# A change to a kernel

A Trainium2 kernel in raw Bass. Each change is traced through the code before it is run; then its result is given, and at the end why.

## The inputs

From the reference program:

~~~python
kernel_name = 'mk_seq_preln_d2_jaxref_r8_2fbc88'
~~~

The reference program's inputs, by name, type and shape:

~~~text
L0_attn_hidden_states: float32 [2, 1024, 256]
L0_attn_in_proj_w: float32 [256, 1288]
L0_attn_conv_w: float32 [768, 4]
L0_attn_conv_b: float32 [768]
L0_attn_dt_bias: float32 [8]
L0_attn_A_log: float32 [8]
L0_attn_D: float32 [8]
L0_attn_norm_w: float32 [512]
L0_attn_out_proj_w: float32 [512, 256]
L0_attn_ln1_w: float32 [256]
L0_attn_ln2_w: float32 [256]
L0_attn_gate_w: float32 [256, 1024]
L0_attn_up_w: float32 [256, 1024]
L0_attn_down_w: float32 [1024, 256]
L0_ffn_lut: float32 [16]
L0_ffn_gate_idx: int32 [688, 256]
L0_ffn_up_idx: int32 [688, 256]
L0_ffn_down_idx: int32 [256, 688]
L1_attn_W_Q: float32 [16, 256, 128]
L1_attn_W_K: float32 [16, 256, 128]
L1_attn_W_V: float32 [16, 256, 128]
L1_attn_W_O: float32 [16, 128, 256]
L1_attn_b_Q: float32 [16, 128]
L1_attn_b_K: float32 [16, 128]
L1_attn_b_V: float32 [16, 128]
L1_attn_b_O: float32 [256]
L1_ffn_router_weight: float32 [8, 256]
L1_ffn_router_bias: float32 [8]
L1_ffn_gate_up_proj: float32 [8, 256, 512]
L1_ffn_gate_up_proj_bias: float32 [8, 512]
L1_ffn_down_proj: float32 [8, 256, 256]
L1_ffn_down_proj_bias: float32 [8, 256]
~~~

## The kernel

This version passes the check below. Parts that the changes do not touch are left out, as marked.

~~~python
from contextlib import ExitStack
import concourse.bass as bass
from concourse import mybir
F32 = mybir.dt.float32
F32R = mybir.dt.float32r
BF16 = mybir.dt.bfloat16
I32 = mybir.dt.int32
U8 = mybir.dt.uint8
ALU = mybir.AluOpType
ACT = mybir.ActivationFunctionType
AX_X = mybir.AxisListType.X
P = 128
BATCH, SEQ, D = 2, 1024, 256
KD = D // P
TILES = BATCH * SEQ // P
# ... lines 16 to 19 left out
INNER, XB, STATE, HEAD, HEADS = 512, 128, 64, 64, 8
# ... lines 21 to 23 left out
TAPS = 4
CHUNKS = SEQ // P
# ... lines 26 to 30 left out
SCORE_SCALE = float(AE) ** -0.5
MASKED = -1.0e30
QT = SEQ // P
EXPERTS, EI = 8, 256
ALPHA, LIMIT = 1.702, 7.0
SLOT_BLOCKS = 2 * QT + EXPERTS - 1
# ... lines 37 to 47 left out
def shared_memory(nc, mem):
# ... lines 49 to 53 left out
    with ExitStack() as early:
        s.plain_hi = early.enter_context(nc.sbuf_tensor("plain_hi", [P, KD, TILES * P], F32))
        s.plain_lo = early.enter_context(nc.sbuf_tensor("plain_lo", [P, KD, TILES * P], F32))
# ... lines 57 to 59 left out
    s.ident = mem.enter_context(nc.sbuf_tensor("ident", [P, P], F32))
    s.upper = mem.enter_context(nc.sbuf_tensor("upper", [P, P], F32))
    s.ones = mem.enter_context(nc.sbuf_tensor("ones", [P, P], F32))
# ... lines 63 to 67 left out
def constants(s):
    def gpsimd(pool):
        pool.memset(s.ident[:, :], 0.0).then_inc(s.consts_ready, 1)
        pool.memset(s.upper[:, :], 1.0).then_inc(s.consts_ready, 1)
        pool.memset(s.ones[:, :], 1.0).then_inc(s.consts_ready, 1)
# ... lines 73 to 79 left out
def norm_stage(nc, sems, mem, s, name, signals, first, source, mode, weight=None, keep=None, slots=1, rows=None):
# ... lines 81 to 86 left out
    def rows_of(i, t):
        if i < GROUPS:
            return normal[:, t, :]
        b, g = divmod(i % GROUPS, GROUPS // BATCH)
# ... lines 91 to 161 left out
    def high_step(act, i, bank=0):
        for k in range(KD):
            act.wait_ge(turned, KD * (first + i) + k + 1)
            act.activation(s.act_hi[:, k, tokens(i)], s.psum[:, bank + k, :], ACT.Copy,
                           scale=1.0 if weight is None else weight[:, k:k + 1]).then_inc(hi_ready, 1)
# ... lines 167 to 179 left out
    def high_half(act, i, k, bank):
        act.wait_ge(turned, KD * (first + i) + k + 1)
        act.activation(s.act_hi[:, k, tokens(i)], s.psum[:, bank, :], ACT.Copy,
                       scale=1.0 if weight is None else weight[:, k:k + 1]).then_inc(hi_ready, 1)
# ... lines 184 to 218 left out
def gated_stages(nc, sems, mem, s, runs, last_norms, residual, x_loaded, table):
    def sem(what):
        return sems.enter_context(nc.semaphore(f"gated_{what}"))
# ... lines 222 to 239 left out
    def tensor(pe):
# ... lines 241 to 255 left out
        def down(n):
# ... lines 257 to 264 left out
            for t in range(TG):
                out = s.psum[:, 4 + t // 2, (t % 2) * D:(t % 2 + 1) * D]
                h_hi_t, h_lo_t = (x[:, n % RING, t * P:(t + 1) * P] for x in (h_hi, h_lo))
                w_hi, w_lo = (x[:, f, :] for x in run["down"])
                pe.matmul(out, h_hi_t, w_hi, start=f == 0 and t % 2 == 0, stop=False, skip_group_check=True)
                pe.matmul(out, h_hi_t, w_lo, start=False, stop=False, skip_group_check=True)
                last = pe.matmul(out, h_lo_t, w_hi, start=False, stop=final, skip_group_check=True)
# ... lines 272 to 287 left out
    def scalar(act, split_next):
        for n, (r, i, f) in enumerate(positions):
            act.wait_ge(products, n + 1)
            act.activation(th[:, n % 2, :], s.psum[:, 2 * (n % 2), :], ACT.Tanh, scale=0.5).then_inc(tanh_ready, 1)
# ... lines 292 to 295 left out
            act.activation(h_hi[:, n % RING, :], hidden[:, n % 2, :], ACT.Copy).then_inc(hi_ready, 1)
# ... lines 297 to 366 left out
def split_weights(nc, sems, name, loaded, jobs):
    hi_ready = sems.enter_context(nc.semaphore(f"{name}_weights_hi"))
    split_ready = sems.enter_context(nc.semaphore(f"{name}_weights_split"))
    def scalar(act):
        act.wait_ge(*loaded)
        for raw, hi, _ in jobs:
            act.activation(hi, raw, ACT.Copy).then_inc(hi_ready, 1)
# ... lines 374 to 379 left out
def table_stage(nc, sems, mem, s, table, table_loaded, gate_idx, up_idx, down_idx, gate_t, up_t, down_t):
    def sem(what):
        return sems.enter_context(nc.semaphore(f"table_{what}"))
# ... lines 383 to 390 left out
    steps = mem.enter_context(nc.sbuf_tensor("table_steps", [P, LUT_SIZE // 2], F32))
    idx = mem.enter_context(nc.sbuf_tensor("table_idx", [P, WIDTH], I32))
# ... lines 393 to 485 left out
    def scalar_grow(act, n):
        for p, at in enumerate(START):
            if n in (at + 1, at + 2):
# ... lines 489 to 497 left out
                for j in range(half * HALF_LEAVES, (half + 1) * HALF_LEAVES):
                    last = act.activation(leaves[0:rows, leaf(p, j), 0:width], bits[0:rows, p % 2, 0, 0:width], ACT.Identity,
                                          scale=steps[0:rows, j:j + 1], bias=table[0:rows, 2 * j:2 * j + 1])
                last.then_inc(leaves_ready, 1)
    def scalar_high(act, n):
        for p, at in enumerate(START):
            if n == at + 5:
                act.wait_ge(turned, p + 1)
                act.wait_ge(zeroed, PADS)
                for rows, first, blocks, step, size, out in pieces[p]["evac"]:
                    act.activation(out[0], turned_view(first, blocks, step, size, rows), ACT.Copy).then_inc(hi_ready, 1)
# ... lines 509 to 533 left out
def mamba_stage(nc, sems, mem, s, w, dma, u, ff, norm_next):
    def sem(what):
        return sems.enter_context(nc.semaphore(f"mamba_{what}"))
    def sb(what, shape, dt=F32):
        return mem.enter_context(nc.sbuf_tensor(f"mamba_{what}", shape, dt))
# ... lines 539 to 546 left out
    QUADS, ROWS = 4, 32
# ... lines 548 to 552 left out
    low_row, own_row, own_low = sb("low_row", [P, 1]), sb("own_row", [P, HEADS]), sb("own_low", [P, HEADS])
# ... lines 554 to 576 left out
    def sequence_steps(last):
        steps = []
        for c in range(CHUNKS + 2):
# ... lines 580 to 584 left out
            parts = [[("A", c, None)] if c < CHUNKS else [],
                     ([("B", c - 1, None)] if 1 <= c <= CHUNKS else []) + ([("C", c - 2, None)] if c >= 2 else []),
                     ([("A_end", c, None)] if c < CHUNKS else []) + ([("C_end", c - 2, None)] if c >= 2 else [])]
            for place, part in enumerate(parts):
# ... lines 589 to 603 left out
    def sequences(engine, step, start=None):
        for e in with_banks(first_steps):
            step(0, *e)
        with engine.Fori(0, BATCH - 1) as b:
# ... lines 608 to 611 left out
        if start:
            start(BATCH - 1)
        for e in with_banks(sequence_steps(True)):
            step(BATCH - 1, *e)
    def prep_vector(dve):
# ... lines 617 to 620 left out
        own = s.ident[:, :].rearrange("p (a r) -> p r a", r=ROWS)
        dve.tensor_reduce(own_row[:, :], own[:, 0:HEADS, :], AX_X, ALU.add)
        dve.tensor_reduce(own_low[:, :], own[:, HEADS:2 * HEADS, :], AX_X, ALU.add)
        dve.drain()
        dve.tensor_tensor(own_row[:, :], own_row[:, :], own_low[:, :], ALU.add)
        dve.tensor_reduce(low_row[:, :], own_low[:, :], AX_X, ALU.add)
        dve.drain()
        dve.tensor_scalar(low_row[:, :], low_row[:, :], -1.0, None, ALU.mult)
# ... lines 629 to 640 left out
        dve.tensor_tensor(v[:, :, :], product, w["dt_bias"][:, :].unsqueeze(1).to_broadcast([P, TILES, HEADS]),
# ... lines 642 to 660 left out
        dve.tensor_tensor(step_da[:, :, :, :], step_dt[:, :, :].unsqueeze(2).to_broadcast(copies),
                          w["A_log"][:, :].unsqueeze(1).unsqueeze(2).to_broadcast(copies), ALU.mult).then_inc(done["dt_done"], 1)
# ... lines 663 to 666 left out
        dve.scalar_tensor_tensor(cum_rows[:, :, :].rearrange("p n q -> p (n q)"), cum_hi.bitcast(F32), low_row[:, 0:1],
                                 s.psum[:, 2, :], ALU.mult, ALU.add).then_inc(done["cum_done"], 1)
    cum_hi = decay[:, 0, 0:TILES // QUADS, :].rearrange("p n q -> p (n q)").bitcast(F32R)
    dt_rows = zs[0:HEADS, :, :, :].rearrange("p a m q -> p (a m q)")[:, 0:BATCH * SEQ]
    dt_v, dt_e, dt_t, dt_l, dt_r = (mixed[:, 0, n, :].rearrange("p (t h) -> p t h", h=HEADS) for n in range(5))
    step_da = mixed[:, 1, 0:ROWS // HEADS, :].rearrange("p a (b k h) -> p (a b) k h", k=ROWS // HEADS, h=HEADS)
    def prep_scalar(act):
# ... lines 674 to 676 left out
        for g in range(GROUPS):
            act.wait_ge(done["dt_rows"], g + 1)
            act.activation(dt_rows[:, g * GROUP:(g + 1) * GROUP], s.psum[0:HEADS, 2 + g, :], ACT.Copy).then_inc(done["dt_copied"], 1)
# ... lines 680 to 682 left out
        act.activation(dt_e[:, :, :], dt_e[:, :, :], ACT.Exp, scale=-1.0).then_inc(done["dt_exp"], 1)
# ... lines 684 to 686 left out
        act.activation(cum_hi, s.psum[:, 2, :], ACT.Copy).then_inc(done["cum_hi"], 1)
# ... lines 688 to 712 left out
    def tensor(pe):
# ... lines 714 to 721 left out
        def step(b, e, bank, old):
# ... lines 723 to 741 left out
            elif kind == "A":
# ... lines 743 to 751 left out
                for k in range(2):
                    last = pe.matmul(s.psum[:, k, :], s.ones[quad, :].bitcast(F32R),
# ... lines 754 to 763 left out
                for k in range(2):
                    last = pe.matmul(s.psum[:, k, :].rearrange("p (r q) -> p r q", r=REP), ident_b[:, :],
                                     mask[:, :].unsqueeze(1).to_broadcast([P, REP, P]), start=False, stop=True,
# ... lines 767 to 794 left out
            elif kind == "C":
# ... lines 796 to 800 left out
                for m in range(Z_BLOCKS):
                    last = pe.matmul(bank[:, D:D + 1], squares[:, m, :], s.ones[:, 0:1], start=m == 0,
# ... lines 803 to 807 left out
    def scalar(act):
        prep_scalar(act)
        def step(b, e, bank, old):
# ... lines 811 to 813 left out
            if kind == "project":
# ... lines 815 to 817 left out
                if what == "conv":
                    act.wait_ge(done["conv_sum"], PER["conv"] * b + max(0, at + 1 - XBC_BLOCKS))
                    act.activation(conv_in[:, m, TAPS - 1:], bank, ACT.Copy)
                    act.wait_ge(done["conv_done"], PER["conv"] * b + max(0, at - 2))
                    act.activation(conv_sum[:, at % 3, :], bank, ACT.Identity, bias=w["conv_b"][:, m:m + 1],
                                   scale=w["conv_w"][:, m, TAPS - 1:TAPS]).then_inc(done["evacuated"], 1)
# ... lines 824 to 827 left out
                else:
                    act.wait_ge(done["gate_done"], PER["z"] * b + max(0, at - 1))
                    act.activation(gate_th[:, at % 2, :], bank, ACT.Tanh, scale=0.5).then_inc(done["gate_tanh"], 1)
            elif kind == "A":
                act.wait_ge(done["turned"], n + 1)
                act.wait_ge(done["state_ready"], 1 + CHUNKS * b + max(0, c - 1))
                act.activation(xb_tok[:, c % 2, :, :].rearrange("p k q -> p (k q)"), s.psum[:, 4, 0:2 * P],
                               ACT.Copy).then_inc(done["xb_copied"], 1)
# ... lines 836 to 842 left out
                for h in range(HEADS):
                    last = act.activation(decay[:, c % 2, h, :], s.psum[:, h // REP, h % REP * P:(h % REP + 1) * P],
                                          ACT.Exp, bias=minus_cum[:, tile, h:h + 1])
                last.then_inc(done["leaves"], 1)
            elif kind == "B":
                act.wait_ge(done["gated"], n + 1)
                act.wait_ge(done["out_ready"], n)
                act.activation(gated_hi[:, :, :], gated[:, :, :], ACT.Copy).then_inc(done["gated_hi"], 1)
                act.activation(squares[:, :, :], gated[:, :, :], ACT.Square).then_inc(done["squares"], 1)
            elif kind == "feed":
                act.wait_ge(*ff["down_loaded"])
                rows = slice(2 * m, 2 * m + 2)
                act.activation(ff["down"][0][:, rows, :], ff["down_raw"][:, rows, :], ACT.Copy).then_inc(ff["down_hi"], 1)
# ... lines 856 to 863 left out
    def vector(dve):
# ... lines 865 to 869 left out
        def step(b, e, bank, old):
# ... lines 871 to 906 left out
            elif kind == "B":
                dve.wait_ge(done["y_ready"], n + 1)
                if c < CHUNKS - 1:
                    dve.tensor_tensor(state[:, :, :], state[:, :, :],
                                      row_exp[:, c % 2, :, P - 1:P].to_broadcast([P, REP, HEAD]), ALU.mult)
# ... lines 912 to 944 left out
    def gpsimd(pool):
# ... lines 946 to 974 left out
        def chunk(b, c):
# ... lines 976 to 982 left out
            if c + 1 < CHUNKS and (c + 1) % QUADS == 0:
                pool.wait_ge(done["rows_ready"], 1 + n + 1)
                pool.tensor_tensor(steps[:, :, :],
                                   cum_rows[:, bass.ds(CHUNKS // QUADS * b + (c + 1) // QUADS, 1), :].to_broadcast([P, HEADS, P]),
                                   own_row[:, :].unsqueeze(2).to_broadcast([P, HEADS, P]),
                                   ALU.mult).then_inc(done["steps"], 1)
            if 0 <= c < CHUNKS:
# ... lines 990 to 992 left out
                pool.tensor_tensor(end_decay[:, :].unsqueeze(2), decay[:, c % 2, :, P - 1:P], step_dt[:, tile, :].unsqueeze(2),
                                   ALU.mult)
                pool.drain()
                pool.tensor_tensor(xdt_decayed[:, :, :].rearrange("p (g r) d -> p g r d", g=2),
                                   xb_tok[:, c % 2, 0, :].rearrange("p (g d) -> p g d", g=2).unsqueeze(2).to_broadcast([P, 2, REP, HEAD]),
                                   end_decay[:, :].rearrange("p (g r) -> p g r", g=2).unsqueeze(3).to_broadcast([P, 2, REP, HEAD]),
# ... lines 999 to 1006 left out
            if 0 <= c < CHUNKS:
                pool.tensor_tensor(skip[:, :, :], xbc[:, par, 0, q].unsqueeze(1).to_broadcast([P, REP, P]),
                                   w["D"][:, :].unsqueeze(2).to_broadcast([P, REP, P]), ALU.mult).then_inc(done["skip_ready"], 1)
        with pool.Fori(0, BATCH - 1) as b:
            for c in range(-1, CHUNKS + 2):
                chunk(b, c)
        for c in range(-1, CHUNKS + 2):
            chunk(BATCH - 1, c)
# ... lines 1015 to 1020 left out
    return dict(vector=vector, scalar=scalar, gpsimd=gpsimd, tensor=tensor, done=(done["out_done"], TILES), prep=(done["prep"], 1),
                projections_done=(done["projected"], BATCH * GB * IP), conv_done=(done["conv_done"], BATCH * PER["conv"]))
# ... lines 1023 to 1031 left out
def attention_stage(nc, sems, mem, s, a, before, norm, routing, bias):
    def sem(what):
        return sems.enter_context(nc.semaphore(f"attn_{what}"))
    def sb(what, shape, dt=F32):
        return mem.enter_context(nc.sbuf_tensor(f"attn_{what}", shape, dt))
# ... lines 1037 to 1049 left out
    w_hi, w_split = sem("w_hi"), sem("w_split")
# ... lines 1051 to 1172 left out
    sections = [{kind: section(kind, b) for kind in kinds} for b in range(BATCH)]
    def sections_of(engine, handle):
        counts = Counts()
        for b in range(BATCH):
# ... lines 1177 to 1209 left out
    def bias_of(e, i, kind):
        if e["what"] == "gather":
            return bias[:, V, bass.ds(i * 2 + e["h"], 1)]
        return bias[:, e["m"], bass.ds(i * 2 + e["h"] + (0 if kind == "first" else 2), 1)]
# ... lines 1214 to 1236 left out
    def sync_early(sp):
        load_qkv_of(sp, 0)
        with nc.allow_non_contiguous_dma(reason="biases, one element for each partition"):
            for n, name in enumerate("QKV"):
                sp.dma_start(bias[:, n, :], a[f"L1_attn_b_{name}"].rearrange("h e -> e h")).then_inc(small_loaded, 16)
        sp.dma_start(b_out[:, :], a["L1_attn_b_O"].partition_broadcast(P)).then_inc(small_loaded, 16)
    def split_early(engine, f):
# ... lines 1244 to 1247 left out
        if engine is nc.scalar:
            if m == Q:
                engine.wait_ge(qkv_loaded, 16 * QKV_LOADS)
            engine.activation(hi, raw, ACT.Copy).then_inc(w_hi, 1)
        else:
            engine.wait_ge(w_hi, m + 1)
            engine.tensor_tensor(lo, raw, hi.bitcast(F32), ALU.subtract).then_inc(w_split, 1)
    def sync(sp):
# ... lines 1256 to 1263 left out
        for b in range(BATCH):
# ... lines 1265 to 1375 left out
    def scalar(act):
# ... lines 1377 to 1379 left out
        def handle(e, counts, b, kind, i):
            what = e["what"]
            if what == "split" and not (b == 0 and kind == "first"):
# ... lines 1383 to 1388 left out
                act.activation(hi, raw, ACT.Copy).then_inc(w_hi, 1)
# ... lines 1390 to 1397 left out
            elif what in ("project", "values", "turn", "moe_turn"):
# ... lines 1399 to 1401 left out
                if what == "project":
                    act.sem_inc(s.wait_over, 1)
                    act.activation(destination(e)[0], work_view(e), ACT.Identity, bias=bias_of(e, i, kind)).then_inc(work_hi, 1)
                else:
                    act.activation(destination(e)[0], work_view(e), ACT.Copy).then_inc(work_hi, 1)
            elif what == "norm" and e["step"] == "turn":
                norm["high"](act, norm_group(e, b))
            elif what == "exp":
                act.wait_ge(max_ready, counts.at("tile", e["tile"] + 1))
                act.activation(probs_view(e), probs_view(e), ACT.Exp, bias=stat(neg_max, e), scale=-1.0,
                               accum_out=stat(sums, e)).then_inc(exp_done, 1)
            elif what == "gather":
                act.wait_ge(summed, 3 + counts.at("pt", group_end(e)))
                act.wait_ge(z_done, 1 + counts.at("z", e["z"]))
                if b == 0 and kind == "start":
                    act.wait_ge(routing.zeroed, 16 * BATCH)
                act.sem_inc(s.wait_over, 1)
                act.activation(z_raw[:, :], s.psum[:, 7, :], ACT.Identity, bias=bias_of(e, i, kind)).then_inc(z_read, 1)
                act.wait_ge(z_read, 1 + counts.at("z", e["z"] + 1))
                act.activation(z[0][:, e["h"], e["g"] * GROUP:(e["g"] + 1) * GROUP], z_raw[:, :], ACT.Copy).then_inc(z_hi, 1)
# ... lines 1422 to 1424 left out
    def vector(dve):
# ... lines 1426 to 1428 left out
        def add_bias(b):
            dve.drain()
            x = s.x[:, b * QT:(b + 1) * QT, :]
            dve.tensor_tensor(x, x, b_out[:, :].unsqueeze(1).to_broadcast([P, QT, D]), ALU.add)
# ... lines 1433 to 1493 left out
    def gpsimd(pool):
# ... lines 1495 to 1501 left out
        def handle(e, counts, b, kind, i):
            if e["what"] == "moe_router":
                routing.split_router_gpsimd(pool)
            elif e["what"] == "moe_scatter":
                choice, part = divmod(e["m"], 4)
                if part == 0:
                    routing.tag_rows(pool, 0, choice)
                for t in (2 * part, 2 * part + 1):
                    routing.scatter(pool, 0, choice, t)
            elif e["what"] == "moe_weights":
                routing.weights.low_gu(pool, e["m"])
            if e["what"] == "split" and not (b == 0 and kind == "first"):
                raw, hi, lo = raw_and_split(e["m"])
                pool.wait_ge(w_hi, counts.at("w", e["w"] + 1))
                pool.tensor_tensor(lo, raw, hi.bitcast(F32), ALU.subtract).then_inc(w_split, 1)
            elif e["what"] == "norm" and e["step"] == "stats":
                norm["roots"](pool, norm_group(e, b))
            elif e["what"] == "invert":
                pool.wait_ge(inverse_ready, counts.at("tile", e["tile"] + 1))
                pool.sem_inc(s.wait_over, 1)
                pool.tensor_scalar(probs_view(e), probs_view(e), stat(inverse, e), 1.0, ALU.mult,
                                   ALU.mult).then_inc(probs_ready, 1)
        sections_of(pool, handle)
    total = {c: sum(sections[b][kind][1][c] * (PAIRS - 2 if kind == "body" else 1) for b in range(BATCH) for kind in kinds)
             for c in ("work", "tile")}
    events, n = sections[BATCH - 1]["last"]
    passed = [e for e in events if e["what"] == "turn"][3 * TG + 2]["work"]
    return dict(sync=sync, sync_early=sync_early, split_early=split_early, tensor=tensor, scalar=scalar, vector=vector, gpsimd=gpsimd,
                done=(work_done, total["work"]), scores_read=(max_ready, total["tile"]),
                tail=(work_ready, total["work"] - n["work"] + passed + 1))
ROW = D + 2
class Routing:
    pass
def moe_routing(nc, sems, mem, s):
    def sem(what):
        return sems.enter_context(nc.semaphore(f"moe_{what}"))
    def sb(what, shape, dt=F32):
        return mem.enter_context(nc.sbuf_tensor(f"moe_{what}", shape, dt))
    r = Routing()
    TB, J, COPIES = QT, SLOT_BLOCKS, 2 * EXPERTS
    r.rows = [sb("rows_0", [P, TB, ROW])]
    r.slots_x = [nc.dram_tensor(f"moe_slots_x_{b}", (J * P, ROW), F32).ap() for b in range(BATCH)]
# ... lines 1544 to 1561 stand in the diff
    r.scattered = [sem(f"scattered_{b}") for b in range(BATCH)]
    r.w_hi, r.w_split_dve = sem("w_hi"), sem("w_split_dve")
    PLACED, CHOSEN = 3, 2
    r.PLACED, SMALL = PLACED, KD + 1
    tile3, turned3 = [P, TB, EXPERTS], [P, EXPERTS, TB]
    n_picks = TB * EXPERTS
    def scratch(b, k, at, words=n_picks):
        return s.plain_hi[:, k, b * SEQ + at * n_picks:b * SEQ + at * n_picks + words]
    def picks(b, at):
        return scratch(b, at // TB, at % TB).rearrange("p (t e) -> p t e", e=EXPERTS)
    def by_expert(b, at):
        return scratch(b, at // TB, at % TB).rearrange("p (e t) -> p e t", t=TB)
    LOGITS, WORK, FIRST, SECOND, CHOICE, SCAN, _, TOTALS, UPTO, PLACE, COMPARED, PAST = range(12)
    def logit_rows(b, g):
        at = b * SEQ + g * GROUP
        return s.plain_lo[0:EXPERTS, 0, at:at + GROUP]
    bias_raw = s.plain_lo[0:COPIES, 1, 0:2 * EI + D]
    def load_small(sp, a):
        with nc.allow_non_contiguous_dma(reason="router weights by partition"):
            for c in range(KD):
                sp.dma_start(router_raw[:, c, :], a["L1_ffn_router_weight"][:, c * P:(c + 1) * P].rearrange("e p -> p e")
                             ).then_inc(r.small_loaded, 16)
        sp.dma_start(router_b[:, :], a["L1_ffn_router_bias"].partition_broadcast(P)).then_inc(r.small_loaded, 16)
    def fill_slots(sp, zeros):
        sp.wait_ge(r.zeros_ready, 2)
        for b in range(BATCH):
            sp.dma_start(r.slots_x[b].rearrange("(j p) d -> p j d", p=P),
                         zeros[:, 0:ROW].unsqueeze(1).to_broadcast([P, J, ROW])).then_inc(r.zeroed, 16)
    def zeros_gpsimd(pool, zeros):
        pool.memset(zeros[:, 0:ROW], 0.0).then_inc(r.zeros_ready, 1)
        pool.wait_ge(r.zeros_ready, 1)
        pool.iota(zeros[:, D:D + 1].bitcast(I32), pattern=[[0, 1]], base=0, channel_multiplier=1).then_inc(r.zeros_ready, 1)
    def load_bias(sp, a):
        for half in range(2):
            part = slice(half * EXPERTS, (half + 1) * EXPERTS)
            sp.dma_start(bias_raw[part, 0:2 * EI], a["L1_ffn_gate_up_proj_bias"]).then_inc(r.bias_loaded, 16)
            sp.dma_start(bias_raw[part, 2 * EI:], a["L1_ffn_down_proj_bias"]).then_inc(r.bias_loaded, 16)
    def consts_gpsimd(pool):
        pool.iota(count_i[:, :], pattern=[[1, J]], base=0, channel_multiplier=0).then_inc(r.consts_made, 1)
        pool.iota(lane_i[:, :], pattern=[[0, 1]], base=0, channel_multiplier=1).then_inc(r.consts_made, 1)
        pool.iota(token_i[:, :, :], pattern=[[SEQ, 2], [P, TB]], base=P, channel_multiplier=1).then_inc(r.consts_made, 1)
        pool.memset(restart[:, :, :], 1.0).then_inc(r.consts_made, 1)
        pool.wait_ge(r.consts_made, 4)
        pool.memset(restart[:, :, 0:1], 0.0).then_inc(r.consts_made, 1)
    def consts_vector(dve):
        dve.tensor_tensor(strict[:, :], s.upper[:, :], s.ident[:, :], ALU.subtract)
        dve.tensor_reduce(low_row[:, :], s.ident[0:COPIES, EXPERTS:COPIES], AX_X, ALU.add)
        dve.wait_ge(r.consts_made, 5)
        dve.tensor_copy(count[:, :], count_i[:, :])
        dve.tensor_copy(lane[:, :], lane_i[:, :])
        dve.drain()
        dve.tensor_scalar(low_row[:, :], low_row[:, :], -1.0, None, ALU.mult)
        dve.tensor_scalar(thresholds[:, :], count[:, 0:TB], float(P), None, ALU.mult)
# ... lines 1615 to 1621 stand in the diff
        act.activation(router[0][:, :, :], router_raw[:, :, :], ACT.Copy).then_inc(r.router_hi, 1)
    def split_router_gpsimd(pool):
        pool.wait_ge(r.router_hi, 1)
        pool.tensor_tensor(router[1][:, :, :], router_raw[:, :, :], router[0][:, :, :].bitcast(F32),
# ... lines 1626 to 1635 stand in the diff
        pe.wait_ge(r.router_split, 1)
        for c in range(KD):
            last = three_passes(pe, out[0:EXPERTS, :], pair_at(router, slice(None), c),
                                pair_at(s.act, slice(None), c, slice(at, at + GROUP)), c == 0, c == KD - 1)
        return last
    def turn_logits(pe, b, out):
        for t in range(TB):
            last = pe.transpose(out[:, t * EXPERTS:(t + 1) * EXPERTS], logit_rows(b, t // TG)[:, t % TG * P:(t % TG + 1) * P],
                                s.ident[0:EXPERTS, 0:EXPERTS])
        return last
    def ranks(pe, b, out):
        pe.wait_ge(r.chosen, CHOSEN * b + 1)
        pe.matmul(out[:, 0:n_picks], strict[:, :], scratch(b, 0, CHOICE), start=True, stop=True)
        return pe.matmul(out[:, n_picks:2 * n_picks], s.ones[:, :], scratch(b, 0, CHOICE), start=True, stop=True)
    def take_rows(dve, b, g, view):
        return dve.tensor_copy(logit_rows(b, g), view[0:EXPERTS, :])
    def take_logits(dve, b, view):
        return dve.tensor_tensor(picks(b, LOGITS), view[:, 0:n_picks].rearrange("p (t e) -> p t e", e=EXPERTS),
                                 router_b[:, :].unsqueeze(1).to_broadcast(tile3), ALU.add)
    def first_of(dve, b, values, top, out):
        order, found = first_is_more[:, :].unsqueeze(1).to_broadcast(tile3), picks(b, SCAN)
        dve.tensor_reduce(top[:, :], values, AX_X, ALU.max)
        dve.drain()
        dve.tensor_tensor(found, values, top[:, :].unsqueeze(2).to_broadcast(tile3), ALU.is_equal)
        dve.drain()
        dve.tensor_tensor(found, found, order, ALU.mult)
        dve.drain()
        dve.tensor_reduce(ratio[:, :], found, AX_X, ALU.max)
        dve.drain()
        dve.tensor_tensor(out, order, ratio[:, :].unsqueeze(2).to_broadcast(tile3), ALU.is_equal)
        dve.drain()
    def choose_first(dve, b):
        dve.drain()
        first_of(dve, b, picks(b, LOGITS), best[0], picks(b, FIRST))
    def choose_second(dve, b):
        dve.scalar_tensor_tensor(picks(b, WORK), picks(b, FIRST), MASKED, picks(b, LOGITS), ALU.mult, ALU.add)
        dve.drain()
        first_of(dve, b, picks(b, WORK), best[1], picks(b, SECOND))
        dve.tensor_tensor(picks(b, CHOICE), picks(b, FIRST), picks(b, SECOND), ALU.add).then_inc(r.chosen, 1)
        dve.tensor_tensor(ratio[:, :], best[1][:, :], best[0][:, :], ALU.subtract).then_inc(r.chosen, 1)
# ... lines 1676 to 1678 left out
    def take_ranks(dve, b, view):
        dve.tensor_copy(by_expert(b, TOTALS), view[:, n_picks:2 * n_picks].rearrange("p (t e) -> p e t", e=EXPERTS))
        return dve.tensor_copy(by_expert(b, PLACE), view[:, 0:n_picks].rearrange("p (t e) -> p e t", e=EXPERTS))
    def count_blocks(dve, b):
        place, upto, compared = by_expert(b, PLACE), by_expert(b, UPTO), by_expert(b, COMPARED)
        dve.drain()
        dve.tensor_tensor_scan(scratch(b, UPTO // TB, UPTO % TB), restart[:, :, :].rearrange("p e t -> p (e t)"),
                               scratch(b, TOTALS // TB, TOTALS % TB), 0.0, ALU.mult, ALU.add)
        dve.drain()
        dve.tensor_tensor(compared, upto[:, :, TB - 1:TB].to_broadcast(turned3), thresholds[:, :].unsqueeze(1).to_broadcast(turned3),
                          ALU.is_gt)
        dve.tensor_tensor(place, place, upto, ALU.add)
        dve.drain()
        dve.tensor_reduce(blocks[:, :], compared, AX_X, ALU.add)
        dve.tensor_tensor(place, place, by_expert(b, TOTALS), ALU.subtract)
        dve.drain()
        dve.tensor_tensor_scan(blocks_upto[:, :], s.ones[:, 0:EXPERTS], blocks[:, :], 0.0, ALU.mult, ALU.add)
        dve.drain()
        dve.tensor_tensor(base[:, :], blocks_upto[:, :], blocks[:, :], ALU.subtract)
        dve.drain()
    def place_rows(dve, b):
        place = by_expert(b, PLACE)
        by_tile = place.rearrange("p e t -> p t e")
        dve.scalar_tensor_tensor(place, base[:, :].unsqueeze(2).to_broadcast(turned3), float(P), place, ALU.mult, ALU.add)
        dve.drain()
        dve.tensor_tensor(picks(b, FIRST), picks(b, FIRST), by_tile, ALU.mult)
        dve.tensor_tensor(picks(b, SECOND), picks(b, SECOND), by_tile, ALU.mult)
        dve.drain()
        dve.tensor_reduce(position[:, 0, :], picks(b, FIRST), AX_X, ALU.add)
        dve.tensor_reduce(position[:, 1, :], picks(b, SECOND), AX_X, ALU.add)
        dve.drain()
        dve.tensor_copy(slot_i[:, b, :, :], position[:, :, :]).then_inc(r.placed, 1)
    def weigh(dve, b):
        tiles = slice(b * TB, (b + 1) * TB)
        dve.wait_ge(r.ratio_ready, b + 1)
        dve.tensor_scalar(best[0][:, :], ratio[:, :], 1.0, None, ALU.add)
        dve.drain()
        dve.reciprocal(weight[:, 0, tiles], best[0][:, :])
        dve.drain()
        dve.tensor_tensor(weight[:, 1, tiles], ratio[:, :], weight[:, 0, tiles], ALU.mult).then_inc(r.placed, 1)
    def find_experts(dve, b):
        full = [P, J, EXPERTS]
        past = scratch(b, PAST // TB, PAST % TB, J * EXPERTS).rearrange("p (j e) -> p j e", e=EXPERTS)
        dve.tensor_tensor(past, count[:, :].unsqueeze(2).to_broadcast(full), blocks_upto[:, :].unsqueeze(1).to_broadcast(full),
                          ALU.is_ge)
        dve.drain()
        dve.tensor_reduce(expert_f[:, :], past, AX_X, ALU.add)
# ... lines 1726 to 1732 stand in the diff
            pool.wait_ge(r.placed, PLACED * b + 2)
            if b == 0:
                pool.wait_ge(r.zeroed, 16 * BATCH)
        else:
            pool.wait_ge(r.scattered[b], 16 * TB)
        rows = r.rows[b]
        pool.tensor_copy(rows[:, :, D:D + 1].bitcast(I32), token_i[:, c, :].unsqueeze(2))
        pool.tensor_copy(rows[:, :, D + 1:D + 2], weight[:, c, b * TB:(b + 1) * TB].unsqueeze(2))
        pool.drain()
    def scatter(pool, b, c, t):
        pool.indirect_dma_start(r.slots_x[b][:, :], bass.IndirectOffsetOnAxis(ap=slot_i[:, b, c, t:t + 1], axis=0),
                                r.rows[b][:, t, :], None).then_inc(r.scattered[b], 16)
    r.load_small, r.fill_slots, r.zeros_gpsimd = load_small, fill_slots, zeros_gpsimd
    r.load_bias, r.consts_gpsimd, r.consts_vector = load_bias, consts_gpsimd, consts_vector
    r.split_router_scalar, r.split_router_gpsimd, r.bias_scalar = split_router_scalar, split_router_gpsimd, bias_scalar
    r.bias_vector, r.row_products, r.turn_logits = bias_vector, row_products, turn_logits
    r.ranks, r.take_rows, r.take_logits = ranks, take_rows, take_logits
    r.choose_first, r.choose_second, r.exp_ratio = choose_first, choose_second, exp_ratio
    r.take_ranks, r.count_blocks, r.place_rows = take_ranks, count_blocks, place_rows
    r.weigh, r.find_experts, r.tag_rows = weigh, find_experts, tag_rows
    r.scatter = scatter
    return r
class ExpertWeights:
    def __init__(self, nc, sems, mem, r):
        self.nc, self.r = nc, r
        GU = KD * 2 * EI
        words = 2 * GU + 2 * KD * D
        with ExitStack() as early:
            self.raw = early.enter_context(nc.sbuf_tensor("moe_weights_raw", [P, EXPERTS, words], F32))
        self.all = mem.enter_context(nc.sbuf_tensor("moe_weights", [P, EXPERTS, words], F32R))
        self.gu_at, self.down_at = (0, GU), (2 * GU, 2 * GU + KD * D)
        self.loaded = [sems.enter_context(nc.semaphore(f"moe_w_loaded_{n}")) for n in range(EXPERTS // 2)]
        self.split_pool = sems.enter_context(nc.semaphore("moe_w_split_pool"))
    def part(self, e, at, n):
        return self.all[:, e, at:at + n]
    def raw_part(self, e, at, n):
        return self.raw[:, e, at:at + n]
    def moving(self, e, what, k):
        at, n = (self.gu_at, 2 * EI) if what == "gu" else (self.down_at, D)
        return tuple(self.all[:, bass.ds(e, 1), start + k * n:start + (k + 1) * n].rearrange("p e n -> p (e n)") for start in at)
    def load(self, sp, a, n):
        for e in (2 * n, 2 * n + 1):
            gu, down = (self.raw_part(e, at[1], KD * m).rearrange("p (k n) -> p k n", k=KD)
                        for at, m in ((self.gu_at, 2 * EI), (self.down_at, D)))
            sp.dma_start(gu, a["L1_ffn_gate_up_proj"][e].rearrange("(k p) n -> p k n", p=P)).then_inc(self.loaded[n], 16)
            sp.dma_start(down, a["L1_ffn_down_proj"][e].rearrange("(k p) n -> p k n", p=P)).then_inc(self.loaded[n], 16)
    def high(self, act, e):
        act.wait_ge(self.loaded[e // 2], 64)
        for at, n, scale in ((self.gu_at, KD * 2 * EI, 1.0), (self.down_at, KD * D, 0.5)):
            act.activation(self.part(e, at[0], n), self.raw_part(e, at[1], n), ACT.Copy, scale=scale).then_inc(self.r.w_hi, 1)
    def low_gu(self, pool, e):
        n = KD * 2 * EI
        lo, raw, hi = self.part(e, self.gu_at[1], n), self.raw_part(e, self.gu_at[1], n), self.part(e, self.gu_at[0], n)
        pool.wait_ge(self.r.w_hi, 1 + 2 * e + 1)
        pool.tensor_tensor(lo, raw, hi.bitcast(F32), ALU.subtract).then_inc(self.split_pool, 1)
    def low_down(self, dve, e):
        n = KD * D
        lo, raw, hi = self.part(e, self.down_at[1], n), self.raw_part(e, self.down_at[1], n), self.part(e, self.down_at[0], n)
        dve.wait_ge(self.r.w_hi, 1 + 2 * e + 2)
        dve.scalar_tensor_tensor(lo, raw, 0.5, hi.bitcast(F32), ALU.mult, ALU.subtract).then_inc(self.r.w_split_dve, 1)
def moe_stage(nc, sems, mem, s, a, r, weights, attention, norm):
    def sem(what):
        return sems.enter_context(nc.semaphore(f"moe_{what}"))
    def sb(what, shape, dt=F32):
        return mem.enter_context(nc.sbuf_tensor(f"moe_{what}", shape, dt))
    def pair(what, shape):
# ... lines 1799 to 1807 stand in the diff
    gate, up, th, hidden = (sb(n, [P, 2, EI]) for n in ("gate", "up", "th", "hidden"))
    r.rows.append(sb("rows_1", [P, TB, ROW]))
    back = [r.rows[0][:, :, 0:D], sb("back", [P, TB, D])[:, :, :]]
    row_loaded = [sem(f"row_loaded_{n}") for n in range(XS)]
    y_stored = sem("y_stored")
    x_turned, x_hi, x_split, own_ready, products, bounded, th_ready, hidden_done = (
        sem(n) for n in ("x_turned", "x_hi", "x_split", "own_ready", "products", "bounded", "th_ready", "hidden_done"))
    hid_turned, hid_hi, hid_split, down_ready, y_ready, added = (
        sem(n) for n in ("hid_turned", "hid_hi", "hid_split", "down_ready", "y_ready", "added"))
    late_ready, late_hi, late_taken = sem("late_ready"), sem("late_hi"), sem("late_taken")
    PARTS = TB // 2
    back_loaded = [sem(f"back_loaded_{n}") for n in range(PARTS)]
    X_BANK, G_BANK, H_BANK, Y_BANK, LATE_BANK = 0, 2, 4, 5, 6
    LATE = {0: [("stats", 0)], 1: [("apply", 0)], 2: [("stats", 1), ("turn", 0)], 3: [("apply", 1), ("turn", 1)], 4: [("turn", 2)],
            5: [("turn", 3)], 6: [("rows", 0)], 7: [("rows", 1)], 8: [("logits", 0)], 9: [("first", 0)], 10: [("second", 0)],
            11: [("ranks", 0)], 12: [("blocks", 0)], 13: [("place", 0)], 14: [("weigh", 0), ("experts", 0)],
            15: [("scatter", 0)], 16: [("scatter", 1)], 17: [("scatter", 2)], 18: [("scatter", 3)]}
    LATE_ORDER = ([("turn", n) for n in range(2 * HALF)] + [("rows", g) for g in range(HALF)] + [("logits", 0), ("ranks", 0)])
    FIRST_AHEAD = 2
    BACK_FROM = J + 7
    def late_view(step):
        return s.psum[:, LATE_BANK + LATE_ORDER.index(step) % 2, :]
    def turned_to(n):
        g, k = divmod(n, KD)
        at = SEQ + g * GROUP
        return pair_at(s.act, slice(None), k, slice(at, at + GROUP))
    def back_of(b, c, p):
        at = P + c * SEQ + p * 2 * P
        return back[c][:, 2 * p:2 * p + 2, :], r.results[b][at:at + 2 * P, :].rearrange("(t p) d -> p t d", p=P)
    def sync(sp):
        sp.wait_ge(*attention["tail"])
        for n in range(2):
            weights.load(sp, a, n)
        def load(n):
            b, j = divmod(n, J)
            if j == 0:
                sp.wait_ge(r.scattered[b], 16 * 2 * TB)
            if n >= XS:
                sp.wait_ge(x_turned, n - XS + 1)
            if n >= XR:
                sp.wait_ge(y_stored, 16 * (n - XR + 1))
            sp.dma_start(xrow[:, n % XR, :], r.slots_x[b][j * P:(j + 1) * P, :]).then_inc(row_loaded[n % XS], 16)
        def load_back(b):
            sp.wait_ge(y_stored, 16 * (b + 1) * J)
# ... lines 1852 to 1859 left out
        for n in range(2, EXPERTS // 2):
# ... lines 1861 to 1874 left out
    def tensor(pe):
        pe.wait_ge(*attention["scores_read"])
        expert = {}
        def load_expert(n):
            b, j = divmod(n, J)
            if j == 0:
                pe.wait_ge(r.placed, r.PLACED * (b + 1))
            expert[n] = pe.value_load(r.expert_i[0:1, b, j:j + 1], min_val=0, max_val=EXPERTS - 1)
        def turn_rows(n):
# ... lines 1884 to 1886 left out
            for k in range(KD):
                last = pe.transpose(s.psum[:, X_BANK + n % 2, k * P:(k + 1) * P], xrow[:, n % XR, k * P:(k + 1) * P], s.ident[:, :])
            last.then_inc(x_turned, 1)
        def gate_up(n):
            out = s.psum[:, G_BANK + n % 2, :]
            if n < EXPERTS:
# ... lines 1893 to 1898 left out
            pe.matmul(out, own[:, n % OR, :], r.bias[:, 0:GU], start=True, stop=False)
# ... lines 1900 to 1910 left out
        def down(n):
# ... lines 1912 to 1915 left out
            pe.matmul(out, own[:, n % OR, :], r.bias[:, GU:], start=True, stop=False)
# ... lines 1917 to 1956 left out
                late(step, m)
    def scalar(act):
        def high_rows(n):
            act.wait_ge(x_turned, n + 1)
            if n >= 2:
                act.wait_ge(products, n - 1)
            act.activation(xt[0][:, n % 2, :], s.psum[:, X_BANK + n % 2, 0:D], ACT.Copy).then_inc(x_hi, 1)
        def late(step, m):
            if step == "turn":
                act.wait_ge(late_ready, LATE_ORDER.index((step, m)) + 1)
                act.activation(turned_to(m)[0], late_view((step, m)), ACT.Copy).then_inc(late_hi, 1)
            elif step == "second":
                r.exp_ratio(act, 1)
        high_rows(0)
        for n in range(N + 2):
            if n + 1 < N:
                high_rows(n + 1)
            if n < N:
                act.wait_ge(bounded, 2 * n + 1)
                act.activation(th[:, n % 2, :], gate[:, n % 2, :], ACT.Tanh, scale=ALPHA / 2).then_inc(th_ready, 1)
            if n >= 2:
                m = n - 2
                act.wait_ge(down_ready, m + 1)
                if m >= YR:
                    act.wait_ge(y_stored, 16 * (m - YR + 1))
                act.activation(y[:, m % YR, :], s.psum[:, Y_BANK, 0:D], ACT.Copy, scale=xrow[:, m % XR, D + 1:D + 2]).then_inc(y_ready, 1)
            if 1 <= n <= N:
                m = n - 1
                act.wait_ge(hid_turned, m + 1)
                if m >= 2:
                    act.wait_ge(down_ready, m - 1)
                act.activation(ht[0][:, m % 2, :], s.psum[:, H_BANK, 0:D], ACT.Copy).then_inc(hid_hi, 1)
            if FIRST_AHEAD <= n + FIRST_AHEAD < EXPERTS:
                weights.high(act, n + FIRST_AHEAD)
            for step, m in LATE.get(n, ()):
                late(step, m)
    def gpsimd(pool):
        def own_rows(n):
            b, j = divmod(n, J)
            if j == 0:
# ... lines 1997 to 2003 stand in the diff
            pool.wait_ge(y_ready, n + 1)
            if n:
                pool.wait_ge(y_stored, 16 * n)
            at = xrow[:, n % XR, D:D + 1].bitcast(I32)
            pool.indirect_dma_start(r.results[b][:, :], bass.IndirectOffsetOnAxis(ap=at, axis=0), y[:, n % YR, :],
                                    None).then_inc(y_stored, 16)
        def late(step, m):
            if step == "stats":
                norm["roots"](pool, GROUPS + HALF + m)
            elif step == "scatter":
                c, part = divmod(m, 2)
                if part == 0:
                    r.tag_rows(pool, 1, c)
                for t in range(part * TG, (part + 1) * TG):
                    r.scatter(pool, 1, c, t)
        own_rows(0)
        for n in range(N):
            if n + 1 < N:
                own_rows(n + 1)
            if FIRST_AHEAD <= n + FIRST_AHEAD < EXPERTS:
                weights.low_gu(pool, n + FIRST_AHEAD)
            if n >= 3:
                store(n - 3)
            for step, m in LATE.get(n, ()):
                late(step, m)
        for n in range(N - 3, N):
            store(n)
    def vector(dve):
        def low_rows(n):
            dve.wait_ge(x_hi, n + 1)
            dve.tensor_tensor(xt[1][:, n % 2, :], s.psum[:, X_BANK + n % 2, 0:D], xt[0][:, n % 2, :].bitcast(F32),
                              ALU.subtract).then_inc(x_split, 1)
        def combine(b, p):
            tiles = slice(b * TB + 2 * p, b * TB + 2 * p + 2)
            dve.wait_ge(back_loaded[p], 32 * (b + 1))
            dve.tensor_tensor(s.x[:, tiles, :], s.x[:, tiles, :], back_of(b, 0, p)[0], ALU.add)
            dve.drain()
            dve.tensor_tensor(s.x[:, tiles, :], s.x[:, tiles, :], back_of(b, 1, p)[0], ALU.add).then_inc(added, 1)
        def late(step, m):
            group, at = GROUPS + HALF + m, (step, m)
# ... lines 2044 to 2072 left out
        for n in range(N + 2):
# ... lines 2074 to 2092 left out
            if FIRST_AHEAD <= n + FIRST_AHEAD < EXPERTS:
# ... lines 2094 to 2101 left out
def program(nc, a, out):
    with ExitStack() as sems, ExitStack() as base:
        s = shared_memory(nc, base)
        def sem(name):
            return sems.enter_context(nc.semaphore(name))
# ... lines 2107 to 2114 left out
        HALF = GROUPS // BATCH
# ... lines 2116 to 2120 left out
        with ExitStack() as layer0:
# ... lines 2122 to 2129 left out
            def small_tile(name, shape):
                return layer0.enter_context(nc.sbuf_tensor(name, shape, F32))
            cols = (XBC_BLOCKS + Z_BLOCKS) * P + HEADS
            w = dict(
                conv_w=small_tile("conv_w", [P, XBC_BLOCKS, TAPS]), conv_b=small_tile("conv_b", [P, XBC_BLOCKS]),
                D=small_tile("w_d", [P, Z_BLOCKS]), norm_w=small_tile("norm_w", [P, Z_BLOCKS]),
# ... lines 2136 to 2194 left out
            with ExitStack() as mem:
                mem.enter_context(nc.sbuf_tensor("down_place", [P, 2, FF // P * D], F32))
# ... lines 2197 to 2208 left out
        with ExitStack() as layer1:
            layer1.enter_context(nc.sbuf_tensor("norm1_place", [P, NORM_WORDS - TG * D], F32))
# ... lines 2211 to 2263 left out
        def _(act):
# ... lines 2265 to 2269 left out
            act.activation(w["out"][0][:, :, :], w["out_raw"][:, :, :], ACT.Copy).then_inc(out_scaled, 1)
# ... lines 2271 to 2306 left out
def kernel(**inputs):
# ... lines 2308 to 2316 left out
    out = nc.dram_tensor("out_0_dram", (BATCH, SEQ, D), F32, kind="ExternalOutput").ap()
# ... lines 2318 to 2320 left out
~~~

## The check

Each version is built for the chip and then run in the instruction-level simulator with its race detector on. The run must end, and the outputs must be finite and agree with the reference within bounds. A version can fail by a data race, a semaphore race, a deadlock, NaN or inf, wrong values, a read of memory that it has not written, or a refusal by the build. The simulator fills memory that was never written with NaN and refuses most reads of bytes that still belong to an earlier tile. The race detector takes semaphore waits and drains, with what follows from them, as order. Queue order serves between TensorE's matmuls and transposes, except in the row-tile case below; on another engine it does not order a compute instruction's write after an earlier compute instruction's read, whatever the distance. It also counts as data races, when nothing orders them, two engines on one PSUM bank and 32-partition quadrant, reads included; two matmuls from different row tiles of one tiling mode into one bank and quadrant; and two Pool instructions in which different Q7 cores both read or both write the same 16 partitions, the cores being counted from each operand's start partition. A wait on an engine's compute instruction covers its earlier compute instructions. Most reads of SBUF or PSUM bytes last written under another tensor's name are refused, padding included.

## Change 1, to the kernel above

~~~diff
--- before.py
+++ after.py
@@ -1544,18 +1544,18 @@
     r.results = [nc.dram_tensor(f"moe_results_{b}", (P + 2 * SEQ, D), F32).ap() for b in range(BATCH)]
     router_raw, router_b = sb("router_raw", [P, KD, EXPERTS]), sb("router_b", [P, EXPERTS])
     router = sb("router_hi", [P, KD, EXPERTS], F32R), sb("router_lo", [P, KD, EXPERTS], F32R)
-    r.bias = sb("bias", [COPIES, 2 * EI + D], F32R)
+    r.bias = sb("bias", [P, 2 * EI + D], F32R)
     strict, first_is_more = sb("strict", [P, P]), sb("first_is_more", [P, EXPERTS])
     count_i, count, thresholds = sb("count_i", [P, J], I32), sb("count", [P, J]), sb("thresholds", [P, TB])
     restart, token_i = sb("restart", [P, EXPERTS, TB]), sb("token_i", [P, 2, TB], I32)
-    lane_i, lane, low_row = sb("lane_i", [COPIES, 1], I32), sb("lane", [COPIES, 1]), sb("low_row", [COPIES, 1])
+    lane_i, lane, low_row = sb("lane_i", [P, 1], I32), sb("lane", [P, 1]), sb("low_row", [COPIES, 1])
     best = [sb(f"best_{n}", [P, TB]) for n in range(2)]
     ratio, position = sb("ratio", [P, TB]), sb("position", [P, 2, TB])
     blocks, blocks_upto, base = (sb(n, [P, EXPERTS]) for n in ("blocks", "blocks_upto", "base"))
     expert_f = sb("expert_f", [P, J])
     weight = sb("weight", [P, 2, TILES])
     slot_i = sb("slot_i", [P, BATCH, 2, TB], I32)
-    r.expert_i, r.sel = sb("expert_i", [P, BATCH, J], I32), sb("sel", [COPIES, BATCH, J])
+    r.expert_i, r.sel = sb("expert_i", [P, BATCH, J], I32), sb("sel", [P, BATCH, J])
     r.small_loaded, r.zeros_ready, r.zeroed, r.bias_loaded = (sem(n) for n in ("small_loaded", "zeros_ready", "zeroed", "bias_loaded"))
     r.consts_made, r.router_hi, r.router_split = sem("consts_made"), sem("router_hi"), sem("router_split")
     r.chosen, r.ratio_ready, r.placed = sem("chosen"), sem("ratio_ready"), sem("placed")
@@ -1615,7 +1615,7 @@
         dve.tensor_scalar(first_is_more[:, :], count[:, 0:EXPERTS], -1.0, float(EXPERTS), ALU.mult, ALU.add)
         dve.drain()
         dve.memset(thresholds[:, 0:1], -1.0)
-        dve.scalar_tensor_tensor(lane[:, :], low_row[:, :], float(EXPERTS), lane[:, :], ALU.mult, ALU.add)
+        dve.scalar_tensor_tensor(lane[0:COPIES, :], low_row[:, :], float(EXPERTS), lane[0:COPIES, :], ALU.mult, ALU.add)
         dve.drain()
     def split_router_scalar(act):
         act.wait_ge(r.small_loaded, 16 * SMALL)
@@ -1626,10 +1626,12 @@
                            ALU.subtract).then_inc(r.router_split, 1)
     def bias_scalar(act):
         act.wait_ge(r.bias_loaded, 64)
-        act.activation(r.bias[:, :], bias_raw, ACT.Copy).then_inc(r.w_hi, 1)
+        act.activation(r.bias[:, :], s.plain_lo[:, 1, 0:2 * EI + D], ACT.Copy, scale=0.0)
+        act.drain()
+        act.activation(r.bias[0:COPIES, :], bias_raw, ACT.Copy).then_inc(r.w_hi, 1)
     def bias_vector(dve):
         dve.wait_ge(r.w_hi, 1)
-        dve.scalar_tensor_tensor(r.bias[:, :], r.bias[:, :].bitcast(F32), low_row[:, 0:1], bias_raw, ALU.mult,
+        dve.scalar_tensor_tensor(r.bias[0:COPIES, :], r.bias[0:COPIES, :].bitcast(F32), low_row[:, 0:1], bias_raw, ALU.mult,
                                  ALU.add).then_inc(r.w_split_dve, 1)
     def row_products(pe, b, g, out):
         at = b * SEQ + g * GROUP
@@ -1726,7 +1728,7 @@
         dve.drain()
         dve.tensor_scalar(expert_f[:, :], expert_f[:, :], float(EXPERTS - 1), None, ALU.min)
         dve.drain()
-        dve.tensor_scalar(r.sel[:, b, :], expert_f[0:COPIES, :], lane[:, 0:1], None, ALU.is_equal)
+        dve.tensor_scalar(r.sel[:, b, :], expert_f[:, :], lane[:, 0:1], None, ALU.is_equal)
         dve.tensor_copy(r.expert_i[:, b, :], expert_f[:, :]).then_inc(r.placed, 1)
     def tag_rows(pool, b, c):
         if c == 0:
@@ -1799,9 +1801,9 @@
         return sb(f"{what}_hi", shape, F32R), sb(f"{what}_lo", shape, F32R)
     J, N, TB = SLOT_BLOCKS, BATCH * SLOT_BLOCKS, QT
     HALF = GROUPS // BATCH
-    COPIES, GU = 2 * EXPERTS, 2 * EI
+    GU = 2 * EI
     XR, XS, YR, OR = 6, 2, 3, 4
-    own, xrow = sb("own", [COPIES, OR, P], F32R), sb("xrow", [P, XR, ROW])
+    own, xrow = sb("own", [P, OR, P], F32R), sb("xrow", [P, XR, ROW])
     xt = pair("xt", [P, 2, D])
     ht = pair("ht", [P, 2, D])
     y = sb("y", [P, YR, D])
@@ -1997,7 +1999,7 @@
                 pool.wait_ge(r.placed, r.PLACED * (b + 1))
             if n >= OR:
                 pool.wait_ge(down_ready, n - OR + 1)
-            pool.tensor_scalar(own[:, n % OR, :], s.ones[0:COPIES, :], r.sel[:, b, j:j + 1], 1.0, ALU.mult,
+            pool.tensor_scalar(own[:, n % OR, :], s.ones[:, :], r.sel[:, b, j:j + 1], 1.0, ALU.mult,
                                ALU.mult).then_inc(own_ready, 1)
         def store(n):
             b = n // J
~~~

### Trace

1. Hunks in order.
- Hunk 1: `r.bias` grows from [16, 768] to [128, 768] F32R; `lane_i`, `lane` to [128, 1]; `r.sel` to [128, 2, 23]. `low_row` stays [16, 1].
- Hunk 2: the fold of `lane` is restricted to rows 0:16.
- Hunk 3: `bias_scalar` gains an activation over all 128 partitions that reads `s.plain_lo[:, 1, 0:768]` with `scale=0.0`, then a drain; the old copy and `bias_vector` are sliced to rows 0:16. Semaphores `bias_loaded`, `w_hi`, `w_split_dve`.
- Hunk 4: `r.sel` is computed on 128 partitions.
- Hunk 5: `own` becomes [128, 4, 128]; the local `COPIES` in `moe_stage` is dropped.
- Hunk 6: `own_rows` reads `s.ones[:, :]` and 128 rows of `r.sel`.

2. Space. SBUF tensors take their bytes on all 128 partitions, and only partition counts change, so the bytes per partition stay as they were.

3. Selector values. `pool.iota(lane_i[:, :], ..., channel_multiplier=1)` now writes p for p = 0..127, and `dve.tensor_copy(lane[:, :], lane_i[:, :])` copies all rows. `low_row` is 0 on rows 0..7 and -1 on rows 8..15. The fold gives rows 0..7 → 0..7, rows 8..15 → 0..7, and leaves row 16 = 16, row 64 = 64, row 127 = 127. Can a row above 15 match an expert? `expert_f` is capped by `float(EXPERTS - 1)`, `ALU.min`, at 7, so `is_equal` gives 0 on rows 16..127. All operands of the fold start at partition 0 and cover 16 partitions. The drain before `dve.tensor_scalar(low_row...)` and the drain ahead of the memset order the writes of `lane` and `low_row` before the fold.

4. `own`. `pool.tensor_scalar(own[:, n % OR, :], s.ones[:, :], r.sel[:, b, j:j + 1], ...)`: all operands start at partition 0, so core k works on partitions 16k..16k+15 in each. n = 0 writes slot 0, n = 4 waits `down_ready` ≥ 1 and reuses slot 0, n = 45 waits for 42 and writes slot 1. `r.sel` is read after `r.placed` ≥ 3(b+1), raised by the `tensor_copy` that follows the `sel` write on VectorE, which covers the earlier instruction. `s.ones` is set on all 128 rows by its memset. Nothing races here.

5. Matmuls. `pe.matmul(out, own[:, n % OR, :], r.bias[:, 0:GU], start=True, ...)` now contracts over 128 rows: stationary [128, 128], moving [128, 512], one bank. The `down` one moves [128, 256]. Rows 16..127 contribute own (0) × bias. That is 0 only if bias rows 16..127 are finite, which rests on the new zeroing activation.

6. The new activation: `act.activation(r.bias[:, :], s.plain_lo[:, 1, 0:2 * EI + D], ACT.Copy, scale=0.0)`. The Trainium skill, "ScalarE: Activation LUTs", states that the engine computes func(scale·in + bias), so the F32 input here is read even with scale 0. It reads partitions 0..127, k = 1, columns 0..767 of `plain_lo`. Who wrote those bytes, under that name?
- `load_bias` writes `bias_raw = s.plain_lo[0:COPIES, 1, 0:768]`: half 0 rows 0..7, half 1 rows 8..15, four DMAs, `bias_loaded` = 64. That covers rows 0..15 only.
- `logit_rows` writes `s.plain_lo[0:EXPERTS, 0, ...]`, k = 0, which is outside the range.
- The routing scratch sits in `plain_hi`.
No printed line writes `plain_lo` rows 16..127 at k = 1.

7. What do those bytes hold? `plain_lo` is allocated inside `with ExitStack() as early:` in `shared_memory`, and released at once. `ExpertWeights` shows the same pattern in full: `self.raw` (F32) is allocated under `early`, then `self.all` (F32R, same shape) takes the space, so the two names alias. The shape [P, KD, TILES * P] matches the indexing `s.act_hi[:, k, tokens(i)]` in `high_step`, and `pair_at(s.act, slice(None), c, slice(at, at + GROUP))`. The lines that allocate `act_hi` and `act_lo` are left out (57 to 59), as are the low writes of the norm stage. Two cases follow from the printed lines, and both end the same way:
- the space is taken by later tensors, the activation pair by shape, so rows 16..127 were last written under another tensor's name, and the check refuses such a read;
- the bytes were never written, so the read is of unwritten memory, filled with NaN.
Only a full-partition write through the name `plain_lo` at k = 1, columns 0..767, left as the last write, would close the suspicion. The printed uses of `plain_hi` and `plain_lo` all write before they read, as scratch, which does not suggest such a write.

8. Is there a race on the same read? If those bytes are the low activations of batch 0, tokens 0..767, their last writer is another engine. `act.wait_ge(r.bias_loaded, 64)` follows DMAs that overwrite rows 0..15 of the same columns. Those DMAs had to be ordered after the full-partition writers and readers of that region, so the new read inherits the order. Later writers of the region had to wait for `bias_vector`, which waits `w_hi` ≥ 1. That increment sits on the third instruction of `bias_scalar` and covers the new read. A race is therefore unlikely, though the call sites are left out.

9. Neighbours on ScalarE. The zeroing write of `r.bias[:, :]` and the copy to `r.bias[0:COPIES, :]` overlap on rows 0..15; `act.drain()` orders them. The `w_hi` count is unchanged: one increment, so `1 + 2 * e + 1` and `1 + 2 * e + 2` still hold (e = 0: 2 and 3; e = 7: 16 and 17). Rows 16..127 reach TensorE through `w_hi` → `bias_vector` → `w_split_dve`; the waits in `gate_up` are left out. `r.bias` rows 16..127 may cover bytes of earlier tensors, but the allocator reserved them with rows 0..15, under the same ordering.

10. Legality. Operands are SBUF, F32 in and F32R out, an immediate scale, as in `high` with `scale=0.5`; starts are at partition 0 and element aligned. A remaining use of `COPIES` in the omitted lines of `moe_stage` would fail at build; the printed lines have none after the change.

11. Weighing. Selector, `own`, matmul shapes and semaphore counts are consistent. The one fault is the read of `s.plain_lo[16:128, 1, 0:768]`, which no printed line writes under that name. It happens on every schedule, at the first instruction of `bias_scalar`, before any matmul could carry a NaN forward. The expected failure is a refused read of bytes last written under another tensor's name, or never written. NaN through 0 × NaN ranks second, and a pass needs an unseen write through `plain_lo`.

Verdict before the run: it reads memory that it has not written, or goes out of bounds (chance of passing: 12 in 100).

### Result

The version read memory that it had not written, or went out of bounds.

~~~text
RuntimeError: Attempt to read data for sbuf tensor plain_lo (id: 9) accessed memory that's potentially conflicting with
  - act_lo (line 58, 
~~~

## Trying a fix

Steps 6 and 7 found this fault. The message names tensor `plain_lo` (id: 9) as read and `act_lo`, line 58, as the conflict, then is cut. The zeroing needs a full-height finite source: `s.ones` has one, set by its memset.

~~~diff
--- before.py
+++ after.py
@@ -1627,5 +1627,5 @@
     def bias_scalar(act):
         act.wait_ge(r.bias_loaded, 64)
-        act.activation(r.bias[:, :], s.plain_lo[:, 1, 0:2 * EI + D], ACT.Copy, scale=0.0)
+        act.activation(r.bias[:, :], s.ones[:, 0:1].to_broadcast([P, 2 * EI + D]), ACT.Copy, scale=0.0)
         act.drain()
         act.activation(r.bias[0:COPIES, :], bias_raw, ACT.Copy).then_inc(r.w_hi, 1)
~~~

The source becomes column 0 of `s.ones`, 1.0 on all 128 partitions, repeated 768 times, so the scale of 0.0 gives exact zeros. Shapes, counts and space stay as they were, and `act.drain()` still orders the copy to rows 0..15. The remaining risks are the step-0 input on ScalarE, the order after the memset through earlier waits, likely since other engines used the constants long before, and a fault hidden later in the matmuls. Chance of passing: 87 in 100.

The patched version passed the check.

The run confirms that column 0 of `s.ones`, repeated 768 times, is accepted as the source and that no second fault was hidden; the patched version was not run on a chip. The patch cures the fault: every byte read is now written under its own name, with no order added and nothing of the change given up. That the memset is ordered before the read rested on left-out waits, and the passing run bears it out in the simulator.

## Why change 1 failed

The deciding rule comes from the check: most reads of bytes last written under another tensor's name are refused, and here `scale=0.0` does not take the read away. Before the change the printed reads of `bias_raw` stopped at row 15, which the four DMAs of `load_bias` write under the name `plain_lo`.

On a chip (not run), rows holding finite `act_lo` values would give 0 after the zero scale, so likely only the checker objects, provided the read is ordered against the writers of `act_lo`, whose lines are not printed.

The trace in hindsight. Steps 6 and 7 decided it: step 6 found that the four DMAs cover rows 0..15 and that the zero scale still reads its input; step 7 inferred the aliasing from the `early` pattern. The allocation of `act_lo` was left out, so step 7 rested on shape and analogy; the message confirms the alias, settles its first case over the never-written one, and excludes an unseen covering write through `plain_lo`. Step 8 rested on left-out call sites and stays open, since the patch removes that read. The patched version keeps the selector, `own`, matmul, `w_hi` and `COPIES` changes, which bears out steps 2 to 5, 9 and 10 in the simulator only, with no hunk tested alone.

To carry over. When a tile is widened and its new partitions are zeroed by an activation with `scale=0.0` on an F32 source, as here, check that every byte of the source was last written under the name read; a scratch name whose scope was released, so that another tensor shares its space, is for most reads valid only on the bytes last written through it.
